# A change to a kernel

A Trainium2 kernel in raw Bass. Each change is traced through the code before it is run; then its result is given, and at the end why.

## The inputs

The reference program's inputs, by name, type and shape:

~~~text
L0_attn_a_x: float32 [8, 256, 128]
L0_attn_a_Wq: float32 [128, 1024]
L0_attn_a_Wk: float32 [128, 1024]
L0_attn_a_Wv: float32 [128, 1024]
L0_attn_a_Wo: float32 [1024, 128]
L0_attn_a_bo: float32 [128]
L0_attn_b_W_in: float32 [772, 128]
L0_attn_b_conv_w: float32 [512, 4]
L0_attn_b_conv_b: float32 [512]
L0_attn_b_dt_bias: float32 [4]
L0_attn_b_A_log: float32 [4]
L0_attn_b_D: float32 [4]
L0_attn_b_norm_w: float32 [256]
L0_attn_b_W_out: float32 [128, 256]
L0_ffn_shared_w1: float32 [512, 128]
L0_ffn_shared_w2: float32 [128, 512]
L0_ffn_experts_w1: float32 [8, 512, 128]
L0_ffn_experts_w2: float32 [8, 128, 512]
L0_ffn_gate_w: float32 [8, 128]
~~~

## The kernel

This version passes the check below. Parts that the changes do not touch are left out, as marked.

~~~python
from contextlib import ExitStack
import numpy as np
import concourse.bass as bass
from concourse import mybir
from concourse.alu_op_type import AluOpType as ALU
F32 = mybir.dt.float32
F32R = mybir.dt.float32r
BF16 = mybir.dt.bfloat16
I32 = mybir.dt.int32
U32 = mybir.dt.uint32
ACT = mybir.ActivationFunctionType
AX = mybir.AxisListType
P = 128
B, N, D = 8, 256, 128
T = B * N // P
TB = N // P
GROUP = 4
GROUPS = T // GROUP
# ... lines 19 to 30 left out
class Norm:
    def __init__(self, nc, ctx):
        def sb(name, shape):
            return ctx.enter_context(nc.sbuf_tensor(f"norm_{name}", shape, F32))
        self.stats = sb("stats", [P, T, 6])
        self.mv = sb("mv", [P, T, 2])
        self.veps = sb("veps", [P, T])
        self.half = sb("half", [P, T])
# ... lines 39 to 44 stand in the diff
            dve.bn_stats(self.stats[:, t, :], X[:, t, :]).then_inc(mean_ok, 1)
        dve.wait_ge(mean_ok, 2 * GROUP * g + GROUP)
        for t in tiles:
            dve.bn_aggr(self.mv[:, t, :], self.stats[:, t, :]).then_inc(mean_ok, 1)
    def roots(self, pool, g, mean_ok, root_ok):
        s = slice(GROUP * g, GROUP * g + GROUP)
        pool.wait_ge(mean_ok, 2 * GROUP * (g + 1))
        pool.tensor_scalar(self.veps[:, s], self.mv[:, s, 1], EPS, None, ALU.add).then_inc(root_ok, 1)
        pool.wait_ge(root_ok, 3 * g + 1)
        pool.tensor_tensor(self.rstd[:, s], self.veps[:, s], self.half[:, s], ALU.pow).then_inc(root_ok, 1)
        pool.wait_ge(root_ok, 3 * g + 2)
        pool.tensor_tensor(self.shift[:, s], self.mv[:, s, 0], self.rstd[:, s], ALU.mult).then_inc(root_ok, 1)
    def normalise(self, act, X, g, root_ok, neg_ok, xn_ok):
        act.wait_ge(root_ok, 3 * (g + 1))
# ... lines 59 to 66 left out
        last = pe.matmul(out, lhsT[a], rhs[b], start=start and i == 0, stop=stop and i == 2)
    return last
def attention_steps(behind, jobs, ahead):
# ... lines 70 to 97 left out
    return s + v[2] + v[3] + ([("xT", 0)] if ahead else [])
def attention_phase(nc, sems, dram, X, w, norm):
    QW = 3 * P
    with ExitStack() as ctx:
        def sb(name, shape, dt=F32):
            return ctx.enter_context(nc.sbuf_tensor(name, shape, dt))
        def sem(name):
            return phase_semaphore(nc, sems, name)
        wq = sb("wq", [P, 2, H * DH], F32R)
        wk = sb("wk", [P, 2, H * DH], F32R)
        wv = sb("wv", [P, 2, H * DH], F32R)
        xT = sb("xT", [P, 2, N], F32R)
# ... lines 110 to 116 stand in the diff
        bias = sb("bias", [P, H, QW])
        stats = sb("stats", [P, TB, 6])
        mv = sb("mv", [P, TB, 2])
# ... lines 120 to 130 left out
        S = sb("S", [P, 4, QW])
# ... lines 132 to 137 left out
        bank = [ctx.enter_context(nc.psum_tensor(f"bank{i}", [P, 512], F32)) for i in range(8)]
# ... lines 139 to 151 left out
        w_in = {name: sem(f"{name}_in") for name in ("wq", "wk", "wv")}
# ... lines 153 to 156 left out
        consts = sem("consts")
        bias_ok = sem("bias_ok")
        xb_ok = sem("xb_ok")
        mean_ok = sem("mean_ok")
# ... lines 161 to 180 left out
        xT_ok = sem("xT_ok")
# ... lines 182 to 190 left out
        x_ok = sem("x_ok")
# ... lines 192 to 201 left out
        with nc.Block() as block:
            @block.sync
            def _(sp):
                x_tiles = dram["x"].rearrange("(t p) d -> p t d", p=P)
                sp.dma_start(X[:, 0:2 * TB, :], x_tiles[:, 0:2 * TB, :]).then_inc(x_in, 16)
                for i, name in enumerate(WEIGHTS):
                    if i >= 2:
                        sp.wait_ge(rest_ok, i - 1)
                    sp.dma_start(w_raw[:, i % 2, :], dram[name]).then_inc(w_in[name], 16)
                    if i == 1:
                        sp.dma_start(wo[:, :], dram["wo"]).then_inc(wo_in, 16)
                        sp.dma_start(X[:, 2 * TB:T, :], x_tiles[:, 2 * TB:T, :]).then_inc(x_rest, 16)
                for name in w:
                    sp.dma_start(w[name][:, :], dram[name]).then_inc(later_in, 16)
                sp.wait_ge(clear_ok, 1)
                for c in range(3):
                    sp.wait_ge(clear_ok, c + 1)
# ... lines 219 to 221 left out
                sp.wait_ge(later_in, 16 * len(w))
                sp.wait_ge(cleared, 16 * 3 * LAYERS)
            @block.gpsimd
            def _(pool):
                pool.dma_start(bo[:, :], dram["bo"].rearrange("(a d) -> a d", a=1).broadcast_to([P, D]))\
                    .then_inc(bo_in, 16)
                pool.memset(ident[:, :], 1.0).then_inc(consts, 1)
                pool.wait_ge(consts, 1)
                pool.affine_select(out=ident[:, :], in_=ident[:, :], compare_op=ALU.is_equal, fill=0.0,
                                   base=0, pattern=[[-1, P]], channel_multiplier=1).then_inc(consts, 1)
# ... lines 232 to 234 left out
                pool.iota(rel_i[:, 0:P], [[-1, P]], base=0, channel_multiplier=1).then_inc(consts, 1)
                pool.iota(rel_i[:, P:QW], [[-1, N]], base=P, channel_multiplier=1).then_inc(consts, 1)
# ... lines 237 to 239 left out
                pool.affine_select(out=relm[:, 0:P], in_=rel[:, 0:P], compare_op=ALU.is_ge, fill=-1e33,
                                   base=0, pattern=[[-1, P]], channel_multiplier=1).then_inc(consts, 1)
                pool.affine_select(out=relm[:, P:QW], in_=rel[:, P:QW], compare_op=ALU.is_ge, fill=-1e33,
                                   base=P, pattern=[[-1, N]], channel_multiplier=1).then_inc(consts, 1)
# ... lines 244 to 255 left out
                def add_bo(b):
                    pool.wait_ge(xn_ok, b + 1)
                    Xb = X[:, bass.ds(b * TB, TB), :]
                    pool.tensor_tensor(Xb, Xb, bo[:, :].rearrange("p (a d) -> p a d", a=1).broadcast_to([P, TB, D]),
                                       ALU.add).then_inc(xb_ok, 1)
# ... lines 261 to 279 left out
                pool.iota(clear_i[:, :], [[P, NSLOT]], base=RESULTS, channel_multiplier=1).then_inc(consts, 1)
# ... lines 281 to 288 left out
            def _(dve):
                def row_stats(b):
                    for t in range(TB):
                        dve.bn_stats(stats[:, t, :], X[:, bass.ds(b * TB + t, 1), :]).then_inc(mean_ok, 1)
                    dve.wait_ge(mean_ok, b * 4 + 2)
                    dve.sem_inc(passed, 1)
                    for t in range(TB):
                        dve.bn_aggr(mv[:, t, :], stats[:, t, :]).then_inc(mean_ok, 1)
                    dve.wait_ge(mean_ok, b * 4 + 4)
                    dve.tensor_scalar(veps[:, :], mv[:, :, 1], EPS, None, ALU.add).then_inc(var_ok, 1)
# ... lines 299 to 306 left out
                def stats_after(b):
                    dve.wait_ge(x_ok, b + 1)
                    dve.sem_inc(passed, 1)
                    for t in range(TB):
                        dve.bn_stats(next_stats[:, t, :], X[:, bass.ds(b * TB + t, 1), :]).then_inc(next_mean, 1)
# ... lines 312 to 316 left out
                    dve.tensor_scalar(next_veps[:, :], next_mv[:, :, 1], EPS, None, ALU.add).then_inc(next_var, 1)
# ... lines 318 to 324 left out
                def xT_left(b):
                    dve.wait_ge(xT_ok, b + 1)
                    dve.tensor_tensor(xT[:, 1, :], side[:, 0:N], xT[:, 0, :], ALU.subtract).then_inc(xT_rest, 1)
# ... lines 328 to 335 left out
                def run(b, steps):
                    for step, p in steps:
# ... lines 338 to 378 left out
                        elif step == "project":
# ... lines 380 to 383 left out
                            dve.tensor_tensor(Xr, O_ps[:, 0:TB * D].rearrange("p (t d) -> p t d", t=TB), Xr,
                                              ALU.add).then_inc(x_ok, 1)
# ... lines 386 to 416 left out
            def _(act):
# ... lines 418 to 425 left out
                def xT_out(b):
                    act.wait_ge(xT_ps, b + 1)
                    act.activation(xT[:, 0, :], side[:, 0:N], ACT.Copy).then_inc(xT_ok, 1)
                def weights_lead(i, name):
                    act.wait_ge(w_in[name], 16)
# ... lines 431 to 471 left out
            def _(pe):
# ... lines 473 to 479 left out
                def q_chunk(b, p, ps):
                    product(pe, ps[:, 0:N], parts(wq, P * p, P), parts(xT, 0, N)).then_inc(q_ps, 1)
                def k_chunk(b, p, ps):
                    product(pe, ps[:, 0:N], parts(wk, P * p, P), parts(xT, 0, N)).then_inc(k_ps, 1)
# ... lines 484 to 486 left out
                def run(b, steps):
# ... lines 488 to 490 left out
                    for step, p in steps:
# ... lines 492 to 518 left out
                        elif step == "values":
                            if p == 0:
                                if behind:
                                    pe.wait_ge(x_ok, b)
# ... lines 523 to 606 left out
ROW = D + 2
# ... lines 608 to 618 left out
def ffn_phase(nc, sems, dram, X, w, norm, layer, out=None):
    with ExitStack() as ctx:
        def sb(name, shape, dt=F32):
            return ctx.enter_context(nc.sbuf_tensor(f"f{layer}_{name}", shape, dt))
        def sem(name):
            return phase_semaphore(nc, sems, f"f{layer}_{name}")
# ... lines 625 to 631 stand in the diff
        tile_no = sb("tile_no", [1, NSLOT])
        result_i = sb("result_i", [P, T, 2], I32)
# ... lines 634 to 656 left out
        after = sb("after", [1, NSLOT, E_N])
# ... lines 658 to 660 left out
        xg = sb("xg", [P, 4, ROW])
# ... lines 662 to 667 left out
        Y = sb("Y", [P, T, 2, D])
        bank = [ctx.enter_context(nc.psum_tensor(f"f{layer}_bank{i}", [P, 512], F32)) for i in range(8)]
        consts = sem("consts")
        copied = sem("copied")
        xT_ps = sem("xT_ps")
        xT_ok = sem("xT_ok")
# ... lines 674 to 685 left out
        so_ok = sem("so_ok")
# ... lines 687 to 696 left out
        back = [sem(f"back{g}") for g in range(GROUPS)]
        stored = sem("stored")
        mean_ok = sem("mean_ok")
# ... lines 700 to 716 stand in the diff
                def load(j, n):
                    sp.dma_start(xg[:, n % 4, :], slots[bass.ds(j * P, P), :]).then_inc(xg_in[n % 4], 16)
                def step(j, n):
                    if n + 4 < J:
                        sp.wait_ge(tag_ok, j + 1)
                        load(j + 4, n)
                sp.wait_ge(sent, 16 * 2 * T)
                for j in range(4):
                    load(j, j)
                slot_steps(sp, step, J)
                for n in range(4):
                    sp.wait_ge(y_out[n], 16 * ((J + 3 - n) // 4))
                for g in range(GROUPS):
                    s = slice(GROUP * g, GROUP * g + GROUP)
                    sp.dma_start(Y[:, s, :, :], results[0:RESULTS, :].rearrange("(p t k) d -> p t k d", p=P, k=2)
                                 [:, s, :, :]).then_inc(back[g], 16)
# ... lines 733 to 749 stand in the diff
                pool.iota(prior_i[:, :], [[-1, E_N]], base=E_N, channel_multiplier=0).then_inc(consts, 1)
# ... lines 751 to 764 stand in the diff
                    for k in range(2):
                        pool.indirect_dma_start(
                            slots, bass.IndirectOffsetOnAxis(ap=slot_i[:, k, t:t + 1].bitcast(U32), axis=0),
                            rows[k][:, t, :], None).then_inc(sent, 16)
                def step(j, n):
                    pool.wait_ge(y_ok, j + 1)
                    pool.sem_inc(passed, 1)
                    pool.indirect_dma_start(
# ... lines 773 to 784 stand in the diff
                def chain(instruction):
                    nonlocal n
                    n += 1
                    instruction.then_inc(stat, 1)
# ... lines 789 to 795 stand in the diff
                for k, choice in enumerate((first, second)):
                    chain(dve.tensor_reduce(best[:, k, :], L[:, :, :], AX.X, ALU.max))
                    chain(dve.tensor_tensor(eq[:, :, :], L[:, :, :], over_experts(best[:, k, :]), ALU.is_equal))
                    chain(dve.tensor_tensor(rank[:, :, :], eq[:, :, :], pr, ALU.mult))
                    chain(dve.tensor_reduce(top[:, k, :], rank[:, :, :], AX.X, ALU.max))
                    chain(dve.tensor_tensor(choice[:, :, :], over_experts(top[:, k, :]), pr, ALU.is_equal))
                    if k == 0:
                        chain(dve.scalar_tensor_tensor(out=L[:, :, :], in0=first[:, :, :], scalar=-LARGE,
                                                       in1=L[:, :, :], op0=ALU.mult, op1=ALU.add))
                dve.tensor_tensor(picked[:, T:2 * T, :], first[:, :, :], second[:, :, :], ALU.add)\
                   .then_inc(picked_ok, 1)
                dve.tensor_tensor(gap[:, :], best[:, 1, :], best[:, 0, :], ALU.subtract).then_inc(gap_ok, 1)
                dve.wait_ge(ratio_ok, 1)
# ... lines 809 to 815 stand in the diff
                                        ALU.add))
                chain(dve.tensor_scalar(tiles_i[:, :], count_i[:, :], 7, None, ALU.logical_shift_right))
                chain(dve.tensor_copy(tiles[:, :], tiles_i[:, :]))
                chain(dve.tensor_tensor_scan(ends[:, :], one8[:, :], tiles[:, :], 0.0, ALU.mult, ALU.add))
                chain(dve.tensor_tensor(starts[:, :], ends[:, :], tiles[:, :], ALU.subtract))
                chain(dve.tensor_scalar(starts[:, :], starts[:, :], float(P), None, ALU.mult))
                chain(dve.tensor_tensor(place[:, :, :], pl,
                                        starts[:, :].rearrange("p (a e) -> p a e", a=1)
                                        .broadcast_to([P, T, E_N]), ALU.add))
                for k, choice in enumerate((first, second)):
                    chain(dve.tensor_tensor(rank[:, :, :], choice[:, :, :], place[:, :, :], ALU.mult))
                    chain(dve.tensor_reduce(slot[:, k, :], rank[:, :, :], AX.X, ALU.add))
# ... lines 828 to 834 left out
                for g in range(GROUPS):
                    dve.wait_ge(so_ps, g + 1)
                    Xg = X[:, GROUP * g:GROUP * g + GROUP, :]
                    dve.tensor_tensor(Xg, bank[6][:, :].rearrange("p (t d) -> p t d", d=D), Xg, ALU.add)\
                       .then_inc(so_ok, 1)
# ... lines 840 to 847 left out
                def step(j, n):
# ... lines 849 to 851 left out
                    if n >= 1:
# ... lines 853 to 855 left out
                        dve.tensor_copy(to[:, m:m + 1], xg[:, m, D:D + 1])
                        dve.tensor_copy(gate[:, m:m + 1], xg[:, m, D + 1:D + 2]).then_inc(tag_ok, 1)
                dve.wait_ge(tile_ok, 1)
                weights(0, 0)
# ... lines 860 to 868 stand in the diff
                for g in range(GROUPS):
                    act.wait_ge(xT_ps, g + 1)
                    act.activation(xT[:, 512 * g:512 * g + 512], bank[g][:, :], ACT.Copy).then_inc(xT_ok, 1)
                for g in range(GROUPS):
                    s = slice(GROUP * g, GROUP * g + GROUP)
                    act.activation(xn2[:, s, 0:D], norm.xn[:, s, 0:D], ACT.Copy).then_inc(copied, 1)
                act.wait_ge(gap_ok, 1)
                act.activation(ratio[:, :], gap[:, :], ACT.Exp).then_inc(ratio_ok, 1)
                for g in range(GROUPS):
                    for c in range(HC):
# ... lines 879 to 881 left out
                        act.activation(hT_s[:, g % 2, c, :], bank[c][:, :], ACT.Silu).then_inc(sh_ok, 1)
                def step(j, n):
                    if n < J:
# ... lines 885 to 887 left out
                        act.activation(hT[:, n % 2, :], bank[2 + n % 2][:, :], ACT.Silu).then_inc(h_ok, 1)
# ... lines 889 to 898 left out
            def _(pe):
                def logits(g):
                    pe.wait_ge(xT_ok, g + 1)
# ... lines 902 to 906 left out
                def hidden(g):
                    for c in range(HC):
                        if g >= 1:
                            pe.wait_ge(sh_ok, (g - 1) * HC + c + 1)
                        pe.matmul(bank[c][:, :], w["s1"][:, P * c:P * c + P],
                                  xT[:, g * GROUP * P:(g + 1) * GROUP * P], start=True, stop=True)\
                          .then_inc(sh_ps, 1)
                def shared_out(g):
                    pe.wait_ge(sh_ok, (g + 1) * HC)
                    if g >= 1:
                        pe.wait_ge(so_ok, g)
                    for t in range(GROUP):
                        for c in range(HC):
# ... lines 920 to 926 stand in the diff
                    last.then_inc(xT_ps, 1)
                    if g >= 1:
# ... lines 929 to 935 stand in the diff
                pe.matmul(bank[5][:, 0:width], below[:, :], flat[:, T * E_N:T * E_N + width], start=True, stop=False)
                for k in range(1, T + 1):
# ... lines 938 to 940 left out
                for g in range(1, GROUPS):
                    hidden(g)
                    shared_out(g - 1)
                shared_out(GROUPS - 1)
                def turn_x(j, n):
# ... lines 946 to 948 left out
                    pe.transpose(bank[n % 2][:, 0:P], xg[:, n % 4, 0:D], ident[:, :]).then_inc(xt_ps, 1)
# ... lines 950 to 972 left out
                        last.then_inc(y_ps, 1)
                pe.wait_ge(tile_ok, 1)
# ... lines 975 to 984 stand in the diff
    GT = ROWS * TB
    BLK = 3
    with ExitStack() as ctx:
        def sb(name, shape, dt=F32):
            return ctx.enter_context(nc.sbuf_tensor(f"m_{name}", shape, dt))
        def sem(name):
            return phase_semaphore(nc, sems, f"m_{name}")
        w_in = sb("w_in", [P, 3 * CH + NH])
        conv_w = sb("conv_w", [P, 4, TAPS])
        conv_b = sb("conv_b", [P, 4])
        dt_bias = sb("dt_bias", [P, NH])
        a_log = sb("a_log", [P, NH])
        d_skip = sb("d_skip", [P, NH])
        norm_w = sb("norm_w", [P, 2])
        w_out = sb("w_out", [P, 2, D])
# ... lines 1000 to 1006 stand in the diff
        raw = sb("raw", [P, T, NH])
        mag = sb("mag", [P, T, NH])
# ... lines 1009 to 1024 left out
        xs = sb("xs", [P, GT, CH])
        xdt = sb("xdt", [P, GT, CH])
        xskip = sb("xskip", [P, GT, CH])
        cb = sb("cb", [P, ROWS, BLK, P])
        decay = sb("decay", [P, 2, ROWS, BLK, NH, P])
        y = sb("y", [P, GT, CH])
        squares = sb("squares", [P, GT, CH])
        ssq = sb("ssq", [P, GT])
        msq = sb("msq", [P, GT])
# ... lines 1034 to 1039 stand in the diff
        mean_ok = sem("mean_ok")
        root_ok = sem("root_ok")
        neg_ok = sem("neg_ok")
        stat = sem("stat")
        rows_w = sem("rows_w")
        taps_ok = sem("taps_ok")
# ... lines 1046 to 1052 stand in the diff
        log_ok = sem("log_ok")
        dA_ok = sem("dA_ok")
        cum_ps = sem("cum_ps")
        cum_ok = sem("cum_ok")
        rows_ps = sem("rows_ps")
        rows_ok = sem("rows_ok")
# ... lines 1059 to 1062 left out
        z_ps = sem("z_ps")
        z_ok = sem("z_ok")
# ... lines 1065 to 1087 left out
        x_ok = sem("x_ok")
        with nc.Block() as block:
            @block.sync
            def _(sp):
                for name, tile in (("w_in", w_in), ("conv_w", conv_w), ("conv_b", conv_b), ("norm_w", norm_w),
                                   ("w_out", w_out)):
                    sp.dma_start(tile[:], dram[name]).then_inc(w_ok, 16)
                for name, tile in (("dt_bias", dt_bias), ("a_log", a_log), ("d_skip", d_skip)):
                    sp.dma_start(tile[:, :], dram[name].broadcast_to([P, NH])).then_inc(p_in, 16)
                sp.dma_start(conv_rows[:, :, :], dram["conv_rows"].rearrange("(a k) c -> a k c", a=1)
                             .broadcast_to([P, TAPS, CH])).then_inc(rows_w, 16)
                sp.wait_ge(rows_ok, 1)
                sp.dma_start(dram["cum_rows"], cum_rows[:, :]).then_inc(rows_out, 16)
                sp.wait_ge(rows_out, 16)
                for g in range(G):
                    r = GT * NH
                    sp.dma_start(spread[:, g * r:(g + 1) * r, :],
                                 dram["cum_rows"][g * r:(g + 1) * r, :].rearrange("(a r) l -> a r l", a=1)
# ... lines 1106 to 1125 stand in the diff
                def far_exponents(g):
                    pool.wait_ge(end_ok, 2 if g else 1)
                    if g >= 2:
                        pool.wait_ge(y_ps, (g - 1) * ROWS)
                    s = g % 2
                    for q in range(ROWS):
                        near = (g * GT + q * TB) * NH
                        far = near + NH
                        pool.tensor_tensor(decay[:, s, q, 1, :, :], spread[:, far:far + NH, :],
                                           over(to_end[:, near:near + NH], P), ALU.add).then_inc(far_ok, 1)
# ... lines 1136 to 1144 left out
                def mean_square(g):
                    pool.wait_ge(msq_ok, g + 1)
                    if g >= 1:
                        pool.wait_ge(x_ok, g * GT)
                    pool.tensor_tensor(yr[:, :], msq[:, :], norm.half[:, 0:GT], ALU.pow).then_inc(yr_ok, 1)
                pool.wait_ge(p_in, 48)
                far_exponents(0)
                for g in range(G):
# ... lines 1153 to 1155 left out
                    if g >= 1:
                        norm.roots(pool, g - 1, mean_ok, root_ok)
                    mean_square(g)
                norm.roots(pool, G - 1, mean_ok, root_ok)
            @block.vector
            def _(dve):
                n = 0
                def chain(instruction):
                    nonlocal n
                    n += 1
                    instruction.then_inc(stat, 1)
# ... lines 1167 to 1176 stand in the diff
                dve.tensor_scalar(onep[:, :, :], small[:, :, :], 1.0, None, ALU.add).then_inc(onep_ok, 1)
                dve.wait_ge(onep_ok, 1)
                chain(dve.tensor_scalar(step_[:, :, :], onep[:, :, :], -1.0, None, ALU.add))
                chain(dve.tensor_scalar(tiny[:, :, :], step_[:, :, :], 0.0, None, ALU.is_equal))
                chain(dve.tensor_tensor(inv[:, :, :], step_[:, :, :], tiny[:, :, :], ALU.add))
                chain(dve.reciprocal(inv[:, :, :], inv[:, :, :]))
                chain(dve.tensor_tensor(inv[:, :, :], inv[:, :, :], small[:, :, :], ALU.mult))
                chain(dve.tensor_tensor(tiny[:, :, :], tiny[:, :, :], small[:, :, :], ALU.mult))
                chain(dve.scalar_tensor_tensor(out=tiny[:, :, :], in0=raw[:, :, :], scalar=0.0, in1=tiny[:, :, :],
                                               op0=ALU.max, op1=ALU.add))
# ... lines 1187 to 1190 left out
                dve.tensor_tensor(dA[:, :].rearrange("p (t h) -> p t h", h=NH), dt[:, :, :], every(a_neg[:, :]),
                                  ALU.mult).then_inc(dA_ok, 1)
# ... lines 1193 to 1195 left out
                dve.tensor_copy(cum_rows[:, :], bank[6][0:T * NH, 0:P]).then_inc(rows_ok, 1)
                def convolve(g):
                    for c in range(2):
                        dve.wait_ge(tap_ok, (g * 2 + c) * 2 + 2)
                        for k in range(TAPS - 1):
                            a = acc[:, c, :].rearrange("p (r l) -> p r l", r=ROWS)
                            dve.scalar_tensor_tensor(out=a, in0=U[:, c, :, k:k + N], scalar=conv_w[:, c, k:k + 1],
                                                     in1=a, op0=ALU.mult, op1=ALU.add).then_inc(conv, 1)
# ... lines 1204 to 1228 left out
                def products(g):
                    for q in range(ROWS):
                        i = g * ROWS + q
                        dve.wait_ge(cb_ps, i + 1)
                        dve.tensor_tensor(cb[:, q, :, :], bank[2 + q][:, 0:BLK * P].rearrange("p (k l) -> p k l", k=BLK),
                                          mask[:, :, :], ALU.mult).then_inc(cb_ok, 1)
                    for q in range(ROWS):
# ... lines 1236 to 1238 left out
                        M = decay[:, g % 2, q, :, :, :]
                        dve.tensor_tensor(M, M, cb[:, q, :, :].rearrange("p k (a l) -> p k a l", a=1)
# ... lines 1241 to 1247 stand in the diff
                        i = g * ROWS + q
                        dve.wait_ge(y_ps, i + 1)
                        yq = y[:, q * TB:q * TB + TB, :].rearrange("p t c -> p (t c)")
                        dve.tensor_tensor(yq, bank[4 + q][:, :],
                                          xskip[:, q * TB:q * TB + TB, :].rearrange("p t c -> p (t c)"), ALU.add)\
                           .then_inc(y1_ok, 1)
                        dve.wait_ge(y1_ok, i + 1)
                        dve.tensor_tensor(yq, yq, z[:, g * GT + q * TB:g * GT + q * TB + TB, :]
                                          .rearrange("p t c -> p (t c)"), ALU.mult).then_inc(yg_ok, 1)
                def mean_squares(g):
                    dve.wait_ge(ssq_ok, (g + 1) * GT)
                    dve.tensor_scalar(msq[:, :], ssq[:, :], 1.0 / CH, EPS, ALU.mult, ALU.add).then_inc(msq_ok, 1)
                def residual(g):
                    dve.wait_ge(yr_ok, g + 1)
                    dve.wait_ge(o_ps, g + 1)
                    for t in range(GT):
                        Xt = X[:, g * GT + t, :]
                        dve.scalar_tensor_tensor(out=Xt, in0=bank[6][:, D * t:D * t + D], scalar=yr[:, t:t + 1],
                                                 in1=Xt, op0=ALU.mult, op1=ALU.add).then_inc(x_ok, 1)
                    dve.wait_ge(x_ok, (g + 1) * GT)
                dve.wait_ge(w_ok, 80)
# ... lines 1269 to 1272 left out
                for g in range(G):
                    times_dt(g)
                    products(g)
                    if g == 0:
                        dve.wait_ge(spread_rest, 16 * (G - 1))
# ... lines 1278 to 1280 left out
                    if g >= 1:
                        residual(g - 1)
                        norm.statistics(dve, X, g - 1, mean_ok)
                    if g + 1 < G:
# ... lines 1285 to 1287 left out
                residual(G - 1)
                norm.statistics(dve, X, G - 1, mean_ok)
            @block.scalar
            def _(act):
# ... lines 1292 to 1297 stand in the diff
                act.activation(small[:, :, :], mag[:, :, :], ACT.Exp, scale=-1.0).then_inc(small_ok, 1)
                act.wait_ge(onep_ok, 1)
                act.activation(log1[:, :, :], onep[:, :, :], ACT.Ln).then_inc(log_ok, 1)
                def taps(g):
                    for c in range(2):
# ... lines 1303 to 1306 left out
                        act.activation(acc[:, c, :], bank[c][:, :], ACT.Identity, bias=conv_b[:, c:c + 1],
                                       scale=conv_w[:, c, TAPS - 1:TAPS]).then_inc(tap_ok, 1)
                def silu(g):
# ... lines 1310 to 1313 left out
                    for c in range(2):
                        act.wait_ge(conv, (g * 2 + c + 1) * (TAPS - 1))
                        act.activation(xbc[:, c, :], acc[:, c, :], ACT.Silu).then_inc(xbc_ok, 1)
# ... lines 1317 to 1336 left out
                def turned_y(g):
                    for k in range(2):
                        act.wait_ge(yT_ps, g * 2 + k + 1)
                        act.activation(yT[:, k, :], bank[4 + k][:, :], ACT.Copy, scale=norm_w[:, k:k + 1])\
# ... lines 1341 to 1350 stand in the diff
                    copy_x(g)
                    if g >= 1:
                        turned_y(g - 1)
                    if g + 1 < G:
                        taps(g + 1)
# ... lines 1356 to 1392 stand in the diff
                            last = pe.matmul(ps.rearrange("p (r l) -> p r l", r=ROWS)[:, :, late:N],
                                             w_taps[:, k, P * c:P * c + P],
# ... lines 1395 to 1417 stand in the diff
                        for u in range(TB):
                            for k in range(2):
                                last = pe.transpose(bank[q][:, CH * u + P * k:CH * u + P * k + P],
                                                    xbc[:, k, P * (q * TB + u):P * (q * TB + u) + P], ident[:, :])
# ... lines 1422 to 1439 left out
                def turn_y(g):
                    pe.wait_ge(yg_ok, g * ROWS + ROWS)
                    for k in range(2):
                        for t in range(GT):
                            last = pe.transpose(bank[4 + k][:, P * t:P * t + P], y[:, t, P * k:P * k + P], ident[:, :])
                        last.then_inc(yT_ps, 1)
                def project_out(g):
                    pe.wait_ge(yT_ok, g * 2 + 2)
                    if g >= 1:
                        pe.wait_ge(x_ok, g * GT)
                    for t in range(GT):
                        for k in range(2):
# ... lines 1452 to 1458 stand in the diff
                    if g >= 1:
                        turn_y(g - 1)
                    if g + 1 < G:
# ... lines 1462 to 1465 left out
                    if g + 1 < G:
                        pe.wait_ge(cb_ok, g * ROWS + 2)
                        project_bc(g + 1)
# ... lines 1469 to 1473 left out
def hybrid_kernel(nc, dram, out, phases="afmf"):
# ... lines 1475 to 1479 left out
    with ExitStack() as ctx:
        X = ctx.enter_context(nc.sbuf_tensor("X", [P, T, D], F32))
        w = {n: ctx.enter_context(nc.sbuf_tensor(f"w_{n}", s, F32)) for n, s in W_SHAPES.items()}
        norm = Norm(nc, ctx)
        layer = 0
        sems = []
        for i, phase in enumerate(phases):
            if phase == "a":
                attention_phase(nc, sems, dram, X, w, norm)
            elif phase == "f":
                ffn_phase(nc, sems, dram, X, w, norm, layer, out if i == len(phases) - 1 else None)
                layer += 1
            elif phase == "m":
                mixer_phase(nc, sems, dram, X, norm)
            end_phase(nc, sems)
        if phases[-1] != "f":
            with nc.semaphore("stored") as stored, nc.Block() as block:
                @block.sync
                def _(sp):
                    sp.dma_start(out.rearrange("(t p) d -> p t d", p=P), X[:, :, :]).then_inc(stored, 16)
                    sp.wait_ge(stored, 16)
def laid_out(i):
    c = np.ascontiguousarray
    a, b, f = (lambda n, k=k: np.asarray(i[k + n]) for k in ("L0_attn_a_", "L0_attn_b_", "L0_ffn_"))
    return {
        "x": c(a("x").reshape(B * N, D)), "wq": c(a("Wq")), "wk": c(a("Wk")), "wv": c(a("Wv")),
        "wo": c(a("Wo").reshape(PAIRS, P, D).transpose(1, 0, 2).reshape(P, PAIRS * D)), "bo": c(a("bo")),
        "s1": c(f("shared_w1").T),
        "s2": c(f("shared_w2").reshape(D, HC, P).transpose(2, 1, 0).reshape(P, HC * D)),
# ... lines 1509 to 1515 stand in the diff
        "norm_w": c(b("norm_w").reshape(2, P).T),
        "w_out": c(b("W_out").T.reshape(2, P, D).transpose(1, 0, 2)),
# ... lines 1518 to 1528 left out
~~~

## The check

Each version is built for the chip and then run in the instruction-level simulator with its race detector on. The run must end, and the outputs must be finite and agree with the reference within bounds. A version can fail by a data race, a semaphore race, a deadlock, NaN or inf, wrong values, a read of memory that it has not written, or a refusal by the build. The simulator fills memory that was never written with NaN and refuses most reads of bytes that still belong to an earlier tile.

## Change 1, to the kernel above

~~~diff
--- before.py
+++ after.py
@@ -39,6 +39,7 @@
         self.rstd = sb("rstd", [P, T])
         self.shift = sb("shift", [P, T])
         self.xn = sb("xn", [P, T, ROW])
+        self.ident = sb("ident", [P, P])
     def statistics(self, dve, X, g, mean_ok):
         tiles = range(GROUP * g, GROUP * g + GROUP)
         for t in tiles:
@@ -110,7 +111,7 @@
         w_raw = sb("w_raw", [P, 2, H * DH])
         wo = sb("wo", [P, PAIRS * D])
         bo = sb("bo", [P, D])
-        ident = sb("ident", [P, P])
+        ident = norm.ident
         rel_i = sb("rel_i", [P, QW], I32)
         rel = sb("rel", [P, QW])
         relm = sb("relm", [P, QW])
@@ -625,7 +626,7 @@
         xn2 = sb("xn2", [P, T, ROW])
         rows = (norm.xn, xn2)
         xT = sb("xT", [P, T * P])
-        ident = sb("ident", [P, P])
+        ident = norm.ident
         prior_i = sb("prior_i", [P, E_N], I32)
         prior = sb("prior", [P, E_N])
         tile_i = sb("tile_i", [1, NSLOT], I32)
@@ -700,17 +701,12 @@
         root_ok = sem("root_ok")
         neg_ok = sem("neg_ok")
         xn_ok = sem("xn_ok")
-        pool_x = sem("pool_x")
-        dve_x = sem("dve_x")
+        x_ok = sem("x_ok")
+        sum_ps = sem("sum_ps")
         passed = sem("passed")
+        sums = [bank[6], bank[7], bank[0], bank[1]]
         slots, results = dram[f"slots{layer}"], dram[f"results{layer}"]
         J = NSLOT
-        def add_results(eng, g, s, done):
-            eng.wait_ge(so_ok, GROUPS)
-            eng.wait_ge(back[g], 16)
-            for k in range(2):
-                eng.tensor_tensor(X[:, s, :], X[:, s, :], Y[:, s, k, :], ALU.add).then_inc(done, 1)
-                eng.wait_ge(done, 2 * g + k + 1)
         with nc.Block() as block:
             @block.sync
             def _(sp):
@@ -733,17 +729,12 @@
                 if out is not None:
                     for g in range(GROUPS):
                         s = slice(GROUP * g, GROUP * g + GROUP)
-                        sp.wait_ge(pool_x, 2 * (g + 1))
-                        sp.wait_ge(dve_x, 2 * (g + 1))
+                        sp.wait_ge(x_ok, g + 1)
                         sp.dma_start(out.rearrange("(t p) d -> p t d", p=P)[:, s, :], X[:, s, :])\
                           .then_inc(stored, 16)
                     sp.wait_ge(stored, 16 * GROUPS)
             @block.gpsimd
             def _(pool):
-                pool.memset(ident[:, :], 1.0).then_inc(consts, 1)
-                pool.wait_ge(consts, 1)
-                pool.affine_select(out=ident[:, :], in_=ident[:, :], compare_op=ALU.is_equal, fill=0.0,
-                                   base=0, pattern=[[-1, P]], channel_multiplier=1).then_inc(consts, 1)
                 pool.memset(below_f[:, :], 1.0).then_inc(consts, 1)
                 pool.memset(ones[:, :], 1.0).then_inc(consts, 1)
                 pool.memset(picked[:, :, :], 0.0).then_inc(consts, 1)
@@ -751,14 +742,14 @@
                 pool.iota(tile_i[:, :], [[1, NSLOT]], base=0, channel_multiplier=0).then_inc(consts, 1)
                 pool.iota(result_i[:, :, :], [[1, 2 * T]], base=0, channel_multiplier=2 * T).then_inc(consts, 1)
                 pool.memset(one8[:, :], 1.0).then_inc(consts, 1)
-                pool.wait_ge(consts, 9)
+                pool.wait_ge(consts, 7)
                 pool.tensor_copy(prior[:, :], prior_i[:, :]).then_inc(consts, 1)
                 pool.affine_select(out=below[:, :], in_=below_f[:, :], compare_op=ALU.is_gt, fill=0.0,
                                    base=0, pattern=[[1, P]], channel_multiplier=-1).then_inc(consts, 1)
                 pool.tensor_copy(tile_no[:, :], tile_i[:, :]).then_inc(consts, 1)
                 for k in range(2):
                     pool.tensor_copy(rows[k][:, :, D], result_i[:, :, k]).then_inc(consts, 1)
-                pool.wait_ge(consts, 14)
+                pool.wait_ge(consts, 12)
                 pool.wait_ge(copied, GROUPS)
                 pool.wait_ge(slot_ok, 1)
                 for t in range(T):
@@ -773,12 +764,9 @@
                         results, bass.IndirectOffsetOnAxis(ap=to[:, n % 4:n % 4 + 1].bitcast(U32), axis=0),
                         yo[:, n % 4, :], None).then_inc(y_out[n % 4], 16)
                 slot_steps(pool, step, J)
-                for g in range(GROUPS):
-                    add_results(pool, g, slice(GROUP * g, GROUP * g + GROUP // 2), pool_x)
-                    if out is None and g >= 1:
-                        norm.roots(pool, g - 1, mean_ok, root_ok)
                 if out is None:
-                    norm.roots(pool, GROUPS - 1, mean_ok, root_ok)
+                    for g in range(GROUPS):
+                        norm.roots(pool, g, mean_ok, root_ok)
             @block.vector
             def _(dve):
                 n = 0
@@ -789,7 +777,7 @@
                     dve.wait_ge(stat, n)
                 def over_experts(x):
                     return x.rearrange("p (t a) -> p t a", a=1).broadcast_to([P, T, E_N])
-                dve.wait_ge(consts, 10)
+                dve.wait_ge(consts, 8)
                 dve.wait_ge(logit_ps, 1)
                 pr = prior[:, :].rearrange("p (a e) -> p a e", a=1).broadcast_to([P, T, E_N])
                 chain(dve.tensor_copy(L[:, :, :], bank[4][:, 0:T * E_N].rearrange("p (t e) -> p t e", e=E_N)))
@@ -809,7 +797,7 @@
                 chain(dve.tensor_scalar(whole[:, :], ratio[:, :], 1.0, None, ALU.add))
                 chain(dve.reciprocal(rows[0][:, :, D + 1], whole[:, :]))
                 chain(dve.tensor_tensor(rows[1][:, :, D + 1], ratio[:, :], rows[0][:, :, D + 1], ALU.mult))
-                dve.wait_ge(consts, 14)
+                dve.wait_ge(consts, 12)
                 dve.wait_ge(place_ps, 1)
                 pl = bank[5][:, 0:T * E_N].rearrange("p (t e) -> p t e", e=E_N)
                 chain(dve.tensor_scalar(count_i[:, :], bank[5][:, T * E_N:(T + 1) * E_N], float(P - 1), None,
@@ -860,9 +848,12 @@
                 turn_x(0, 0)
                 slot_steps(dve, step, J + 1)
                 for g in range(GROUPS):
-                    add_results(dve, g, slice(GROUP * g + GROUP // 2, GROUP * g + GROUP), dve_x)
+                    dve.wait_ge(sum_ps, g + 1)
+                    Xg = X[:, GROUP * g:GROUP * g + GROUP, :]
+                    dve.tensor_tensor(Xg, sums[g][:, :].rearrange("p (t d) -> p t d", d=D), Xg, ALU.add)\
+                       .then_inc(x_ok, 1)
                     if out is None:
-                        dve.wait_ge(pool_x, 2 * (g + 1))
+                        dve.wait_ge(x_ok, g + 1)
                         norm.statistics(dve, X, g, mean_ok)
             @block.scalar
             def _(act):
@@ -920,7 +911,6 @@
                             last = pe.matmul(bank[6][:, D * t:D * t + D], hT_s[:, g % 2, c, P * t:P * t + P],
                                              w["s2"][:, D * c:D * c + D], start=(c == 0), stop=(c == HC - 1))
                     last.then_inc(so_ps, 1)
-                pe.wait_ge(consts, 2)
                 for g in range(GROUPS):
                     for t in range(GROUP):
                         last = pe.transpose(bank[g][:, P * t:P * t + P], norm.xn[:, GROUP * g + t, 0:D], ident[:, :])
@@ -929,7 +919,7 @@
                         logits(g - 1)
                 logits(GROUPS - 1)
                 hidden(0)
-                pe.wait_ge(consts, 11)
+                pe.wait_ge(consts, 9)
                 pe.wait_ge(picked_ok, 1)
                 width = (T + 1) * E_N
                 flat = picked[:, :, :].rearrange("p t e -> p (t e)")
@@ -975,10 +965,17 @@
                 pe.wait_ge(sh_ok, GROUPS * HC)
                 turn_x(0, 0)
                 slot_steps(pe, step, J + 1)
+                for g in range(GROUPS):
+                    pe.wait_ge(back[g], 16)
+                    for k in range(2):
+                        last = pe.matmul(sums[g][:, :], ident[:, :], Y[:, GROUP * g:GROUP * g + GROUP, k, :],
+                                         start=(k == 0), stop=(k == 1))
+                    last.then_inc(sum_ps, 1)
 NH = 4
 HD = 64
 CH = NH * HD
 TAPS = 4
+XBC = CH + NH
 def mixer_phase(nc, sems, dram, X, norm):
     ROWS = 2
     G = B // ROWS
@@ -1000,7 +997,7 @@
         conv_rows = sb("conv_rows", [P, TAPS, CH])
         w_taps = sb("w_taps", [P, TAPS, CH])
         xT = sb("xT", [P, T * P])
-        ident = sb("ident", [P, P])
+        ident = norm.ident
         upto = sb("upto", [P, P])
         mask = sb("mask", [P, BLK, P])
         a_neg = sb("a_neg", [P, NH])
@@ -1034,6 +1031,7 @@
         yr = sb("yr", [P, GT])
         yT = sb("yT", [P, 2, GT * P])
         bank = [ctx.enter_context(nc.psum_tensor(f"m_bank{i}", [P, 512], F32)) for i in range(8)]
+        z_bank = bank[4:8] + bank[0:4]
         w_ok = sem("w_ok")
         p_in = sem("p_in")
         consts = sem("consts")
@@ -1046,7 +1044,7 @@
         xn_ok = sem("xn_ok")
         xT_ps = sem("xT_ps")
         xT_ok = sem("xT_ok")
-        dt_ps = sem("dt_ps")
+        raw_in = sem("raw_in")
         raw_ok = sem("raw_ok")
         small_ok = sem("small_ok")
         onep_ok = sem("onep_ok")
@@ -1106,20 +1104,17 @@
                                  .broadcast_to([P, r, P])).then_inc(spread_rest if g else spread_in, 16)
             @block.gpsimd
             def _(pool):
-                pool.memset(ident[:, :], 1.0).then_inc(consts, 1)
                 pool.memset(upto[:, :], 1.0).then_inc(consts, 1)
                 pool.memset(mask[:, :, :], 1.0).then_inc(consts, 1)
                 pool.memset(U[:, :, :, 0:TAPS - 1], 0.0).then_inc(consts, 1)
-                pool.wait_ge(consts, 4)
-                pool.affine_select(out=ident[:, :], in_=ident[:, :], compare_op=ALU.is_equal, fill=0.0,
-                                   base=0, pattern=[[-1, P]], channel_multiplier=1).then_inc(consts, 1)
+                pool.wait_ge(consts, 3)
                 for tri in (upto[:, :], mask[:, 0, :], mask[:, 2, :]):
                     pool.affine_select(out=tri, in_=tri, compare_op=ALU.is_ge, fill=0.0,
                                        base=0, pattern=[[1, P]], channel_multiplier=-1).then_inc(consts, 1)
                 pool.wait_ge(w_ok, 80)
                 pool.wait_ge(rows_w, 16)
                 for k in range(TAPS):
-                    last = pool.tensor_tensor(w_taps[:, k, :], w_in[:, 2 * CH:3 * CH], conv_rows[:, k, :], ALU.mult)
+                    last = pool.tensor_tensor(w_taps[:, k, :], w_in[:, XBC + CH:XBC + 2 * CH], conv_rows[:, k, :], ALU.mult)
                 last.then_inc(taps_ok, 1)
                 def over(x, n):
                     return x.rearrange("p (h a) -> p h a", a=1).broadcast_to([P, NH, n])
@@ -1167,10 +1162,12 @@
                     dve.wait_ge(stat, n)
                 def every(x):
                     return x.rearrange("p (a h) -> p a h", a=1).broadcast_to([P, T, NH])
-                dve.wait_ge(dt_ps, 1)
                 dve.wait_ge(p_in, 48)
-                chain(dve.tensor_tensor(raw[:, :, :], bank[4][:, 0:T * NH].rearrange("p (t h) -> p t h", h=NH),
-                                        every(dt_bias[:, :]), ALU.add))
+                for t in range(T):
+                    dve.wait_ge(z_ok, t + 1)
+                    dve.tensor_tensor(raw[:, t, :], z_bank[t % 8][:, CH:XBC], dt_bias[:, :], ALU.add)\
+                       .then_inc(raw_in, 1)
+                dve.wait_ge(raw_in, T)
                 chain(dve.tensor_scalar(mag[:, :, :], raw[:, :, :], -1.0, None, ALU.mult))
                 dve.tensor_tensor(mag[:, :, :], raw[:, :, :], mag[:, :, :], ALU.max).then_inc(raw_ok, 1)
                 dve.wait_ge(small_ok, 2)
@@ -1241,7 +1238,6 @@
                                           .broadcast_to([P, BLK, NH, P]), ALU.mult).then_inc(m_ok, 1)
                 def gated(g):
                     dve.wait_ge(skip_ok, g + 1)
-                    dve.wait_ge(z_ok, T // 2)
                     if g >= 1:
                         dve.wait_ge(ssq_ok, g * GT)
                     for q in range(ROWS):
@@ -1292,6 +1288,9 @@
                 for g in range(GROUPS):
                     act.wait_ge(xT_ps, g + 1)
                     act.activation(xT[:, 512 * g:512 * g + 512], bank[g][:, :], ACT.Copy).then_inc(xT_ok, 1)
+                for t in range(T):
+                    act.wait_ge(z_ps, t + 1)
+                    act.activation(z[:, t, :], z_bank[t % 8][:, 0:CH], ACT.Silu).then_inc(z_ok, 1)
                 act.wait_ge(p_in, 48)
                 act.activation(a_neg[:, :], a_log[:, :], ACT.Exp).then_inc(small_ok, 1)
                 act.wait_ge(raw_ok, 1)
@@ -1341,10 +1340,6 @@
                            .then_inc(yT_ok, 1)
                 act.wait_ge(w_ok, 80)
                 taps(0)
-                for t in range(T // 2):
-                    act.wait_ge(z_ps, t + 1)
-                    act.activation(z[:, 2 * t:2 * t + 2, :], bank[(3, 4, 5, 6)[t % 4]][:, :]
-                                   .rearrange("p (t c) -> p t c", t=2), ACT.Silu).then_inc(z_ok, 1)
                 silu(0)
                 decays(0)
                 for g in range(G):
@@ -1356,37 +1351,36 @@
                         silu(g + 1)
                         decays(g + 1)
                     square(g)
+                    if g == G - 1:
+                        turned_y(g)
                     if g >= 1:
                         norm.normalise(act, X, g - 1, root_ok, neg_ok, xn_ok)
-                turned_y(G - 1)
                 norm.normalise(act, X, G - 1, root_ok, neg_ok, xn_ok)
             @block.tensor
             def _(pe):
-                pe.wait_ge(consts, 8)
-                def raw_dt(g):
+                def gate_and_dt(g):
                     pe.wait_ge(xT_ok, g + 1)
                     for t in range(GROUP * g, GROUP * g + GROUP):
-                        last = pe.matmul(bank[4][:, NH * t:NH * t + NH], xT[:, P * t:P * t + P],
-                                         w_in[:, 3 * CH:3 * CH + NH], start=True, stop=True)
-                    if g == GROUPS - 1:
-                        last.then_inc(dt_ps, 1)
+                        if t >= 8:
+                            pe.wait_ge(z_ok, t - 7)
+                            pe.wait_ge(raw_in, t - 7)
+                        pe.matmul(z_bank[t % 8][:, 0:XBC], xT[:, P * t:P * t + P], w_in[:, 0:XBC],
+                                  start=True, stop=True).then_inc(z_ps, 1)
                 for g in range(GROUPS):
                     for t in range(GROUP):
                         last = pe.transpose(bank[g][:, P * t:P * t + P], norm.xn[:, GROUP * g + t, 0:D], ident[:, :])
                     last.then_inc(xT_ps, 1)
-                    if g == 0:
-                        pe.wait_ge(w_ok, 80)
-                    else:
-                        raw_dt(g - 1)
-                raw_dt(GROUPS - 1)
+                pe.wait_ge(w_ok, 80)
+                for g in range(GROUPS):
+                    gate_and_dt(g)
                 def project_x(g):
                     xg = xT[:, g * ROWS * N:(g + 1) * ROWS * N]
                     for c in range(2):
-                        pe.matmul(bank[c][:, :], w_in[:, CH + P * c:CH + P * c + P], xg, start=True, stop=True)\
+                        pe.matmul(bank[c][:, :], w_in[:, XBC + P * c:XBC + P * c + P], xg, start=True, stop=True)\
                           .then_inc(xbc_ps, 1)
-                def project_bc(g, chunks=(0, 1)):
+                def project_bc(g):
                     xg = xT[:, g * ROWS * N:(g + 1) * ROWS * N]
-                    for c in chunks:
+                    for c in range(2):
                         ps = bank[7 if c else 2][:, :]
                         for k in range(TAPS - 1, -1, -1):
                             late = TAPS - 1 - k
@@ -1395,23 +1389,16 @@
                                              xg.rearrange("p (r l) -> p r l", r=ROWS)[:, :, 0:N - late],
                                              start=(late == 0), stop=(k == 0))
                         last.then_inc(xbc_ps, 1)
+                pe.wait_ge(z_ok, T)
+                pe.wait_ge(raw_in, T)
                 project_x(0)
-                pe.wait_ge(taps_ok, 1)
-                project_bc(0, (0,))
+                pe.wait_ge(consts, 6)
                 pe.wait_ge(dA_ok, 1)
                 pe.matmul(bank[5][:, 0:T * NH], upto[:, :], dA[:, :], start=True, stop=True).then_inc(cum_ps, 1)
                 pe.wait_ge(cum_ok, 1)
                 pe.transpose(bank[6][0:T * NH, 0:P], cum[:, :], ident[:, :]).then_inc(rows_ps, 1)
-                project_bc(0, (1,))
-                for t in range(T):
-                    if t % 2 == 0 and t >= 8:
-                        pe.wait_ge(z_ok, t // 2 - 3)
-                    if t == 6:
-                        pe.wait_ge(rows_ok, 1)
-                    last = pe.matmul(bank[(3, 4, 5, 6)[t // 2 % 4]][:, CH * (t % 2):CH * (t % 2) + CH],
-                                     xT[:, P * t:P * t + P], w_in[:, 0:CH], start=True, stop=True)
-                    if t % 2:
-                        last.then_inc(z_ps, 1)
+                pe.wait_ge(taps_ok, 1)
+                project_bc(0)
                 def turn_x(g):
                     pe.wait_ge(xbc_ok, g * 4 + 4)
                     for q in range(ROWS):
@@ -1452,7 +1439,7 @@
                             last = pe.matmul(bank[6][:, D * t:D * t + D], yT[:, k, P * t:P * t + P], w_out[:, k, :],
                                              start=(k == 0), stop=(k == 1))
                     last.then_inc(o_ps, 1)
-                pe.wait_ge(z_ok, T // 2)
+                pe.wait_ge(rows_ok, 1)
                 for g in range(G):
                     turn_x(g)
                     scores(g)
@@ -1509,7 +1496,7 @@
         "e1": c(f("experts_w1").transpose(2, 0, 1).reshape(D, E_N * HID)),
         "e2": c(f("experts_w2").reshape(E_N, D, HC, P).transpose(3, 0, 2, 1).reshape(P, E_N * HC * D)),
         "gate": c(f("gate_w").T),
-        "w_in": c(b("W_in").T), "conv_w": c(b("conv_w").reshape(4, P, 4).transpose(1, 0, 2)),
+        "w_in": c(b("W_in")[[*range(CH), *range(3 * CH, 3 * CH + NH), *range(CH, 3 * CH)]].T), "conv_w": c(b("conv_w").reshape(4, P, 4).transpose(1, 0, 2)),
         "conv_rows": c(b("conv_w")[CH:].T),
         "conv_b": c(b("conv_b").reshape(4, P).T), "dt_bias": c(b("dt_bias").reshape(1, 4)),
         "a_log": c(b("A_log").reshape(1, 4)), "d_skip": c(b("D").reshape(1, 4)),
~~~

### Trace

1. The hunks in order.
 - `Norm` gains `ident` [P, P]; attention, ffn and mixer alias it.
 - ffn: `pool_x`/`dve_x` and `add_results` go; `x_ok`, `sum_ps` and `sums = [bank[6], bank[7], bank[0], bank[1]]` come in. The SP store waits `x_ok`.
 - ffn pool: the identity build goes, `consts` waits become 7 and 12, and `norm.roots` runs in a plain loop.
 - ffn DVE: `consts` waits become 8 and 12; the final add reads `sums[g]`.
 - ffn PE: the `consts` 2 wait goes, 11 becomes 9, and identity matmuls sum `Y` into `sums[g]`.
 - Mixer: `XBC`, `z_bank = bank[4:8] + bank[0:4]`, `raw_in` for `dt_ps`; pool identity gone, `consts` wait 3; `w_taps` slice moved.
 - Mixer DVE: `raw` is built per tile from `z_bank`; `gated` loses its `z_ok` wait.
 - Mixer ACT: the z loop moves up, and the last `turned_y` moves inside the loop.
 - Mixer PE: `gate_and_dt`, new column offsets, reordered projections, `consts` 6.
 - Host: `w_in` columns are permuted.

2. Identity. Who writes `norm.ident` before its ffn and mixer reads? Attention's pool does, by `memset` and `affine_select`, and the default phases "afmf" start with "a"; `end_phase` stands between phases. The bytes are written under that name before any later phase reads them.

3. ffn `consts`. Before the 7 wait the pool issues `below_f`, `ones`, `picked`, `prior_i`, `tile_i`, `result_i`, `one8`: 7. Then `prior` 8, `below` 9, `tile_no` 10, two row tags 12. DVE needs `prior` at 8, PE needs `below` at 9, and the row tags need 12. Every number agrees.

4. ffn sums. For g=0, k=0,1 PE writes bank[6] from `Y[:, 0:4, k, :]`, 512 fp32 values, exactly one bank. Is DVE's shared-output read of bank[6] finished, now that `wait_ge(so_ok, GROUPS)` has gone? PE waits `back[0]` 16. SP issues that DMA after its `tag_ok` and `y_out` waits. DVE increments `tag_ok` after its four `so_ok` adds, and the Trainium skill states that VectorE's queue is strict FIFO. The code's `to` copy likewise relies on the following `gate` copy's increment. The final add's read of X then follows through `sum_ps`. Banks 0 and 1 held slot transposes whose consumers lead to `y_out`; some of the lines that read them are left out. The verdict does not rest on this place.

5. ffn tail. DVE adds the whole group of four tiles and increments `x_ok` to g+1; SP waits g+1 before storing, and statistics wait g+1 too. One PSUM and one SBUF input is legal for VectorE. Pool roots for g=0..3 wait on `mean_ok` 8, 16, 24, 32, which DVE reaches without needing these roots. No cycle appears.

6. Mixer columns. The host order is z 0:256, dt 256:260, x 260:516, BC 516:772. `XBC` = 260. `project_x` uses 260+128c, `w_taps` uses 516:772, and dt is read from output columns 256:260. All match; 260 output columns fit a bank of 512.

7. Mixer PE opening. T = 16, GROUPS = 4. PE first issues all four transpose groups: group g goes into bank[g], so banks 0, 1, 2, 3, each incrementing `xT_ps`. ACT runs `act.wait_ge(xT_ps, g + 1)` and copies bank[g] to `xT`, incrementing `xT_ok`. Then PE waits `w_ok` 80 and runs `gate_and_dt(0..3)`.
 - g=0: wait `xT_ok` 1; t=0..3 write z_bank[0..3], which are banks 4, 5, 6, 7. None is a transpose bank.
 - g=1: wait `xT_ok` 2; t=4..7 write z_bank[4..7], which are banks 0, 1, 2, 3. Here `t >= 8` is false, so no `z_ok` or `raw_in` wait applies.
 - g=2: t=8 writes bank 4 after `z_ok` 1 and `raw_in` 1; g=3: t=15 writes bank 3 after both reach 8.

8. Is ACT's read of banks 2 and 3 finished when t=6 and t=7 write them? `xT_ok` at 2 says the copies of bank[0] and bank[1] are done, so t=4 and t=5 are covered. The copy of bank[2] raises `xT_ok` to 3 and that of bank[3] to 4. PE waits for 3 only in `gate_and_dt(2)`, after t=6 and t=7 were issued.

9. Can another edge order them? `w_ok` comes from SP's weight DMAs and says nothing of ACT's copies. ACT's z loop starts after all four copies, but PE does not wait on `z_ok` until t=8. Earlier PE waits in this block are only `w_ok` and `xT_ok` 1 and 2. So the t=6 matmul into bank[2] and ACT's copy out of bank[2] are unordered, and likewise t=7 and bank[3]. The Trainium skill's PSUM page says two engines on the same bank and quadrant at once collide, without arbitration. An overwritten transpose would also corrupt `xT` for groups 2 and 3. The removed code put dt into bank[4] and so had no such overlap.

10. The z evacuation. ACT reads z_bank[t%8] after `z_ps` t+1 and raises `z_ok`; DVE reads columns 256:260 after `z_ok` t+1, so the two readers are apart. PE reuse at t>=8 waits on both, and `project_x(0)` waits on both at 16. This part closes.

11. Moved `consts` wait. `U`'s padding is memset by the pool, and `project_x(0)` now precedes PE's `consts` 6. DVE copies `cum_rows` from bank[6], which depends on the PE matmul behind `consts` 6, before `convolve(0)`; the `mask` reads follow the later `cb_ps`. The count 3+3 = 6 is right.

12. Remaining order. `project_bc(0)` keeps `taps_ok`; `rows_ok` is waited before the main loop reuses bank[6]. `turned_y(G-1)` before `normalise` of G-2 needs `yT_ps`, which depends on `yg_ok`, not on `normalise`. The dropped `z_ok` wait in `gated` is covered by DVE's own wait up to `z_ok` 16 for `raw`.

13. Weighing. The one finding is in `gate_and_dt(1)`: bank[2] and bank[3] are rewritten by PE on `xT_ok` 2 while ACT's copies for 3 and 4 are unordered. The missing order holds on every schedule, so the detector should report it in the mixer phase before any output is compared. The forecast is a PSUM data race.

Verdict before the run: it fails with a data race (chance of passing: 4 in 100).

### Result

The version failed with a data race.

~~~text
PsumBankConflict: PSUM bank conflict (core 0): PE WRITE(m_bank2) and the earlier Activation READ(m_bank2) both use PSUM bank 2, partitions 0-31, and nothing orders them: the earlier instruction is Activation instruction #601 and engine PE is only synchronized with Activation instructions through #600.
Prior Instruction I-5593 : ACT Activation wait:S[m_xT_ps]>=3 out=[dt.float32@m_xT_set+1024:[[2048, 128], [1, 512]]] in=[dt.float32@m_bank2_set:[[512, 128], [1, 512]], 0, 1, 0] func=ActivationFunctionType.Copy  update:S[m_xT_ok]++1
Current Instruction I-5840 :  PE Matmult out=[dt.float32@m_bank2_set:[[512, 128], [1, 260]]] in=[dt.float32@m_w_in_set:[[772, 128], [1, 260]], dt.float32@m_xT_set+768:[[2048, 128], [1, 128]]] start_tensor_calc=True stop_tensor_calc=True tile_size=(128, 128) tile_position=(0, 0)  update:S[m_z_ps]++1
~~~

## Trying a fix

Steps 8 and 9 found this. In the message, Activation instruction #601 is the `xT` copy of bank 2 (`S[m_xT_ps]>=3`), PE's matmul of 260 columns is t=6, and PE is ordered only through #600. The repair must supply `xT_ok` 4 before bank 3 as well.

~~~diff
--- before.py
+++ after.py
@@ -1360,5 +1360,5 @@
             def _(pe):
                 def gate_and_dt(g):
-                    pe.wait_ge(xT_ok, g + 1)
+                    pe.wait_ge(xT_ok, GROUPS if g else 1)
                     for t in range(GROUP * g, GROUP * g + GROUP):
                         if t >= 8:
~~~

`gate_and_dt(0)` writes banks 4 to 7 and needs only the first copy. From g=1 on PE holds until all four copies are done, so t=4 to t=7 overwrite banks 0 to 3 safely. All transposes are issued before the wait and ACT's copies need nothing later from PE, so no deadlock follows. No count or space changes. The risk left is a later fault in the reordered mixer or the last ffn that this one hid. Chance of passing: 88 in 100.

The patched version passed the check.

The failing message names only t=6 and bank 2; that t=7 and bank 3 lacked the same order is read from the code. With both ordered the run passes; nothing further is reported, and the patched version was not run on a chip. The patch cures the fault with somewhat more order than needed: t=4 and t=5 needed only the count 2, and t=6 only 3. It gives up their possible overlap with the later copies and no part of the change. A per-tile wait inside the loop of `gate_and_dt` would keep that overlap.

## Why change 1 failed

The deciding rule is in the Trainium skill's PSUM page: two engines on one bank and quadrant need ordering. That page says the chip does not arbitrate, so on a chip the copy can read wrong data whenever the accesses overlap; a late `w_ok` could hide it. The earlier kernel put dt in `bank[4]` and passed `raw_dt(GROUPS - 1)`, waiting for all four copies, before `project_x(0)` touched banks 0 and 1.

The trace in hindsight. The forecast was right, by the right cause. Steps 7 to 9 decided it, and the message confirms them.

Step 4 left open the slot readers of banks 0 and 1. The patched version keeps `sums` and passes, so in the simulator that doubt closes. Steps 11 and 12 lean on call sites of `convolve` and `turn_y` that are left out. The patched version keeps the mixer reordering and the shared `norm.ident`, so those doubts close there too. The trace named no second fault, and the passing run showed none.

To carry over. When a rotation of PSUM banks is extended onto banks that another engine still evacuates, check the first trip through each bank against that evacuation's count, not only the reuse guard for later trips.
